# A change to a kernel

A Trainium2 kernel in raw Bass. Each change is traced through the code before it is run; then its result is given, and at the end why.

## The inputs

From the reference program:

~~~python
kernel_name = 'mk_conv_seq_d2_conv_nchw96_r4_490bd8'
~~~

The reference program's inputs, by name, type and shape:

~~~text
x: float32 [4, 24, 64, 64]
L0_conv_rpb_table: float32 [225, 3]
L0_conv_qkv_w: float32 [72, 24]
L0_conv_qkv_b: float32 [72]
L0_conv_proj_w: float32 [24, 24]
L0_conv_proj_b: float32 [24]
L0_conv_norm1_g: float32 [24]
L0_conv_norm1_b: float32 [24]
L0_conv_norm2_g: float32 [24]
L0_conv_norm2_b: float32 [24]
L0_conv_pin_w: float32 [126, 24]
L0_conv_dw_w: float32 [126, 1, 3, 3]
L0_conv_pout_w: float32 [24, 63]
L1_conv_w1: float32 [24, 24]
L1_conv_b1: float32 [24]
L1_conv_g1: float32 [24]
L1_conv_be1: float32 [24]
L1_conv_m1: float32 [24]
L1_conv_v1: float32 [24]
L1_conv_wg: float32 [48, 48]
L1_conv_bg: float32 [48]
L1_conv_gg: float32 [48]
L1_conv_beg: float32 [48]
L1_conv_mg: float32 [48]
L1_conv_vg: float32 [48]
L1_conv_w2: float32 [24, 48]
L1_conv_b2: float32 [24]
L1_conv_g2: float32 [24]
L1_conv_be2: float32 [24]
L1_conv_m2: float32 [24]
L1_conv_v2: float32 [24]
L1_conv_wf1: float32 [96, 24]
L1_conv_bf1: float32 [96]
L1_conv_wf2: float32 [24, 96]
L1_conv_bf2: float32 [24]
~~~

## The kernel

This version passes the check below. Parts that the changes do not touch are left out, as marked.

~~~python
from contextlib import ExitStack
import concourse.bass as bass
from concourse import mybir
F32 = mybir.dt.float32
F32R = mybir.dt.float32r
ALU = mybir.AluOpType
ACT = mybir.ActivationFunctionType
AX = mybir.AxisListType
B, C, H, W = 4, 24, 64, 64
NT = H * W
WS, SHIFT = 8, 4
NH, HD = 3, 8
HID = 63
BC = B * C
G2 = 2 * C
F4 = 4 * C
CH = 512
NCH = NT // CH
WT = WS * WS
NREG = 4
KX = BC + 1 + NREG
TOK = CH // 128
GR = TOK * 4
SPLIT = C // 2
STACKS = ((0, SPLIT), (SPLIT, C))
RS = 9 * SPLIT
MASKED = -100.0
LN_EPS, BN_EPS = 1e-5, 1e-5
PACK = {
# ... lines 30 to 41 left out
PACK_W = _at
PACK_LOADS = (0, PACK_AT["rpb"], PACK_AT["wproj"], PACK_W)
V_N1G, V_N1B = range(2)
(X_B1, X_G1, X_BE1, X_M1, X_V1, X_B2, X_G2, X_BE2, X_M2, X_V2, X_BF2, X_BNEPS) = range(12)
PAD = 128
VW = 2 * HD + 2
RING = 4
def build(nc, xw, xt, feat, pack, out):
    scratch = nc.dram_tensor("scratch", [B, PAD + C * NT + PAD], F32, kind="Internal").ap()
    with ExitStack() as ctx:
        def sb(stack, name, shape, dt=F32):
            return stack.enter_context(nc.sbuf_tensor(name, shape, dt))
        def sem(name):
            return ctx.enter_context(nc.semaphore(name))
        psum = ctx.enter_context(nc.psum_tensor("psum", [128, 8 * 512], F32))
        def bank(n, cols=512):
            return psum[:, 512 * n:512 * n + cols]
        pk = sb(ctx, "pk", [128, PACK_W])
# ... lines 60 to 79 left out
        mt = sb(until_y, "mt", [BC + 1, CH])
        def wt(name, c0=0, c1=None):
            r, c = PACK[name]
            a = PACK_AT[name]
            return pk[0:r, a + c0:a + (c if c1 is None else c1)]
        def vec(n):
            return wt("vecs", n, n + 1)
        def vec_x(n):
            return wt("vecs_x", n, n + 1)
        wca, wcb = wt("pina"), wt("pinb")
# ... lines 90 to 105 left out
        gf = sb(late, "gf", [F4, 2, B, CH])
# ... lines 107 to 112 left out
        yo = sb(graph, "yo", [128, 2, CH])
# ... lines 114 to 118 left out
        def stack(n, b):
            return ((sta[0:RS, 0, :], stb[0:RS, 0, :]), (sta[0:RS, 1, :], stb[0:RS, 1, :]),
                    (sta2[:, :], stb2[:, :]), (sta[0:RS, 0, :], stb[0:RS, 0, :]))[b][n]
# ... lines 122 to 153 left out
        h_doubled = sem("h_doubled")
        gg_ready, gf_ready, x1_zeroed = sem("gg_ready"), sem("gf_ready"), sem("x1_zeroed")
# ... lines 156 to 159 left out
        w2_made, x3_ready, wf1_made, wf2_made, yo_ready = (
            sem(n) for n in ("w2_made", "x3_ready", "wf1_made", "wf2_made", "yo_ready"))
        xj_in = [[sem(f"xj_in{n}{a}") for a in range(2)] for n in range(4)]
        stored = [sem(f"stored{par}") for par in range(2)]
        last_stored = [sem(f"last_stored{n}") for n in range(2)]
        S1, T1, S2, T2, SG, TG, BF = 0, 1, 2, 3, 4, 5, 6
        R1, RG, R2, ONE, SPARE = 9, 10, 11, 12, 13
        def col(n, rows=128):
            return small[0:rows, n:n + 1]
        def wait(eng, s, count):
            if isinstance(count, int) and count <= 0:
                return
            eng.wait_ge(s, count)
        def chunk(buf, n):
            return buf[:, bass.ts(n, CH)]
        def own_rows(p):
            return slice(64 * p, 64 * p + 64)
        def other_rows(p):
            return slice(64 * (1 - p), 64 * (1 - p) + 64)
        def identity_of(p, par):
            rows = other_rows(p)
            dst = stq[rows, par, p].rearrange("k w (j q) -> k (w j) q", q=WT)
            return dst, wt("eye", rows.start, rows.stop)[rows].unsqueeze(1).to_broadcast([64, 2 * WS, WT])
        def positions_of(p, par):
            rows = other_rows(p)
            dst = kmv[rows, par, p].rearrange("k w h n -> k w (h n)")
            return dst, wt("rpb")[rows].unsqueeze(1).to_broadcast([64, WS, NH * WT])
        def keys_of(p, h, par, at=7, w0=0, w1=WS):
            rows = own_rows(p)
            return (kmv[rows, par, p, w0:w1, h, :],
                    bank(at, WT * (w1 - w0))[rows].rearrange("k (w n) -> k w n", n=WT), wt("scales", h, h + 1)[rows])
        def queries_of(r, par, at=6, w0=0, w1=WS):
            p, j = divmod(r, 2)
            rows = slice(32 * r, 32 * r + 32)
            return (stq[rows, par, p, w0:w1, WT * j:WT * j + WT],
                    bank(at, WT * (w1 - w0))[rows].rearrange("k (w n) -> k w n", n=WT), wt("scales", 3, 4)[rows])
        FIRST_K, FIRST_Q = (7, 4), (6, 3)
        def x1_bank(m):
            return 5 if m < NCH - 3 else 6
        def y_count(par, b):
            return 16 * (1 if par else 3) * (b + 1)
        def x1_count(par, b):
            return 16 * 5 * (b + 1)
        def store_y(queue, m):
            b, i = divmod(m, 2)
            queue.wait_ge(y_ready, m + 1)
            tokens = scratch[b, PAD:PAD + C * NT].rearrange("(t c) -> t c", c=C)
            def rows_of(row, groups):
                part = tokens[W * row:W * (row + 8 * groups)]
                return part.rearrange("(g p k) c -> p g (k c)", g=groups, k=TOK)
            def half_of(row):
                return tokens[W * row:W * (row + 4)].rearrange("(p k) c -> p (k c)", k=TOK)
            done = y_stored[i]
            if i:
                queue.dma_start(rows_of(32 - SHIFT, 4), ytok[:, 1]).then_inc(done, 16)
            else:
                queue.dma_start(rows_of(8 - SHIFT, 3), ytok[:, 0, 1:4]).then_inc(done, 16)
                queue.dma_start(half_of(H - SHIFT), ytok[0:64, 0, 0]).then_inc(done, 16)
                queue.dma_start(half_of(0), ytok[64:128, 0, 0]).then_inc(done, 16)
        def load_stack(queue, b, n):
            c0, c1 = STACKS[n]
            for y in range(3):
                src = scratch[b]
                off = PAD + (y - 1) * W - 1 + c0 * NT
                src = bass.AP(src.tensor, src.offset + off, [[NT, c1 - c0], [1, 3], [1, NT]])
                queue.dma_start(stack(n, b)[y:RS:3], src).then_inc(stack_in[n][b], 16)
        out_rows = out.rearrange("b c h w -> (b c) (h w)")
        def x_of(c):
            return x1[:, c // 4, 8 * (c % 4):8 * (c % 4) + 8].rearrange("p r w -> p (r w)")
        def result_of(c, j, h):
            b, n = 2 * (c // 4) + j, 4 * h + c % 4
            rows = 64 * h + 32 * j
            return out_rows[C * b:C * b + C, n * CH:(n + 1) * CH], yo[rows:rows + C, c % 2, :]
        def store_last(queue, j, h):
            queue.wait_ge(yo_ready, NCH + h)
            queue.dma_start(*result_of(NCH - 1, j, h)).then_inc(last_stored[j], 16)
        OUT_AT = {16 * (n // 4) + 10 + 2 * (n % 4): n for n in range(NCH - 2)}
        GRAPH_AT = 21
        LATE = 26
        def conv_bank(u):
            return u % 4 if u < LATE else u % 2
        def bank_free(u):
            return u - 3 if u < LATE else u - 1
        def out_bank(n):
            return 4 if n < 4 else 2 if n < NCH - 1 else 1
        def first_bank(n):
            return 5 if n < 4 else 3 if n < NCH - 1 else 2
        def graph_bank(c):
            return 6 if c < 4 else 0
        def w2_bank(c):
            return 4 if c < 4 else 2
        def result_bank(c):
            return (4, 3, 2, 3)[c] if c < 4 else 3
        def gates_before_out(n):
            return 16 * (n // 4) + 10 + 2 * (n % 4)
        def place_xj(queue, c, a):
            queue.wait_ge(xj_ready, c + 1)
            for d in range(2):
                own, other = 64 * a + 32 * d, 64 * a + 32 * (1 - d)
                queue.dma_start(chunk(stacked[d], c)[other:other + C], xj[own:own + C, c % 4, :])\
                    .then_inc(xj_in[c % 4][a], 16)
        def place_of(u):
            b, k = divmod(u, NCH)
            return b, 4 * (k % 2) + k // 2
        block = ctx.enter_context(nc.Block())
        @block.sync
        def _(sp):
            p0, p1, p2, p3 = PACK_LOADS
            def load_tokens(m):
                if m >= RING:
                    sp.wait_ge(cen_ready, m - RING + 1)
                sp.dma_start(xtok[:, m % RING], xt[:, GR * C * m:GR * C * (m + 1)]).then_inc(x_in[m % RING], 16)
            def load_channels(m):
                if m >= RING:
                    sp.wait_ge(x1s_ready, m - RING + 1)
                sp.dma_start(xin[:, m % RING], chunk(xw, m)).then_inc(channels_in[m % RING], 16)
            def store_x1(m):
# ... lines 277 to 281 left out
                for g in range(4):
                    src = x1s[C * g:C * g + C, i]
                    def half(h):
                        return x1[64 * h + 32 * j:64 * h + 32 * j + C, pair]
                    if g == 0:
                        sp.dma_start(half(1 - i)[:, H // 2 - SHIFT:H // 2], src[:, 0:SHIFT]).then_inc(x1_stored[i], 16)
                        sp.dma_start(half(i)[:, 0:8 - SHIFT], src[:, SHIFT:8]).then_inc(x1_stored[i], 16)
                    else:
                        sp.dma_start(half(i)[:, 8 * g - SHIFT:8 * g + 8 - SHIFT], src).then_inc(x1_stored[i], 16)
            def wait_for_y(b):
                for par in range(2):
                    sp.wait_ge(y_stored[par], y_count(par, b))
# ... lines 294 to 323 left out
            wait_for_y(2)
            sp.wait_ge(scores_made, WS * NCH)
            load_stack(sp, 2, 0)
            load_stack(sp, 2, 1)
            store_x1(6)
            store_x1(7)
            wait_for_y(3)
            sp.wait_ge(conv_made, NCH)
            load_stack(sp, 3, 0)
            load_stack(sp, 3, 1)
            for c in (1, 2, 3, 5, 6, 7):
                place_xj(sp, c, 0)
            store_last(sp, 0, 0)
            store_last(sp, 1, 0)
            store_last(sp, 0, 1)
            for par in range(2):
                sp.wait_ge(stored[par], 16 * B * (NCH // 2 - par))
                sp.wait_ge(last_stored[par], 32)
        @block.gpsimd
        def _(pool):
            g = nc.gpsimd
            g.memset(col(ONE, 128), 1.0).then_inc(one_ready, 1)
            g.memset(stq[:, 0], 0.0).then_inc(queries_zeroed, 1)
            g.memset(val[:], 0.0).then_inc(values_zeroed, 1)
            pool.wait_ge(values_zeroed, 1)
            blocks = val.rearrange("k a t p j h c -> k (a t p j h) c")
            for w in range(2):
                l = g.memset(blocks[64 * w:64 * w + 64, :, 2 * HD + w:2 * HD + w + 1], 1.0)
            l.then_inc(value_ones, 1)
            pool.wait_ge(first_in, 16)
# ... lines 354 to 363 left out
            def centre(m):
                pool.wait_ge(sum_ready, m + 1)
                g.tensor_scalar(mean[:, :], sums[:, 0, :], 1.0 / C, None, ALU.mult).then_inc(mean_ready, 1)
                pool.wait_ge(mean_ready, m - 1)
                g.tensor_tensor(cen[:, m % 2], xtok[:, m % RING].rearrange("p (g c) -> p g c", c=C),
                                mean[:, :].unsqueeze(2).to_broadcast([128, GR, C]), ALU.subtract).then_inc(cen_ready, 1)
            def first_norm(m):
                pool.wait_ge(var_ready, m + 1)
                pool.wait_ge(xhat_ready, m)
                g.tensor_tensor(rstd[:, 0, :], var[:, 0, :], power[:, :], ALU.pow).then_inc(rstd_ready, 1)
                pool.wait_ge(rstd_ready, m + 1)
                pool.wait_ge(xs_turned, m)
                g.tensor_tensor(xhat[:, :, :].rearrange("p k (r c) -> p (k r) c", c=C), cen[:, m % 2],
                                rstd[:, 0, :].unsqueeze(2).to_broadcast([128, GR, C]), ALU.mult).then_inc(xhat_ready, 1)
            def second_norm(m):
# ... lines 379 to 393 left out
                g.tensor_tensor(ytok[:, par].rearrange("p g (k c) -> p k g c", c=C),
                                cen2[:, par].rearrange("p (k g) c -> p k g c", g=4),
                                wt("shift2").unsqueeze(1).unsqueeze(1).to_broadcast([128, TOK, 4, C]), ALU.add)\
                    .then_inc(y_ready, 1)
            def edges(b):
                for n in range(2):
                    image = stack(n, b).rearrange("k (h w) -> k h w", w=W)
                    pool.wait_ge(stack_in[n][b], 48)
                    def mask(part, side):
                        return g.tensor_scalar(part, part, wt("edge", side, side + 1), None, ALU.mult)
                    mask(image[:, 0, :], 2)
                    mask(image[:, H - 1, :], 3).then_inc(bordered[n], 1)
                    pool.wait_ge(bordered[n], b + 1)
                    mask(image[:, :, 0:1], 0)
                    mask(image[:, :, W - 1:W], 1).then_inc(edged[n], 1)
# ... lines 409 to 426 left out
                if m >= 2:
                    second_norm(m - 2)
                if m == 6:
                    edges(0)
            edges(1)
            second_norm(6)
            second_norm(7)
            edges(2)
            edges(3)
            for c in (1, 2, 3):
                place_xj(pool, c, 1)
            for c in range(NCH - 1):
                if c in (1, 3, 4):
                    place_xj(pool, 5 if c == 1 else c + 3, 1)
                pool.wait_ge(yo_ready, c + 1)
                for j in range(2):
                    for h in range(2):
                        pool.dma_start(*result_of(c, j, h)).then_inc(stored[c % 2], 16)
        @block.tensor
        def _(pe):
            mm = nc.tensor.matmul
            def first_qk():
                pe.wait_ge(xs_ready, 1)
                pe.wait_ge(rows_in, 16)
                for half in range(2):
                    part = slice(256 * half, 256 * half + 256)
                    mm(bank(FIRST_K[half], 256), wt("wk"), xs[:, 0, part], start=True, stop=True)                        .then_inc(first_k_made, 1)
                    mm(bank(FIRST_Q[half], 256), wt("wq"), xs[:, 0, part], start=True, stop=True)                        .then_inc(first_q_made, 1)
            def make_q(m):
                pe.wait_ge(xs_ready, m + 1)
                mm(bank(6), wt("wq"), xs[:, m % 2, :], start=True, stop=True).then_inc(q_made, 1)
            def make_k(m):
                wait(pe, x1s_ready, m - 2)
                mm(bank(7), wt("wk"), xs[:, m % 2, :], start=True, stop=True).then_inc(k_made, 1)
            def make_v(m, at=6):
                wait(pe, stq_ready, m)
                for t in range(TOK):
                    l = mm(bank(at)[:, BC * t:BC * t + BC], xs[:, m % 2, 128 * t:128 * t + 128], wt("wv"),
                           start=True, stop=True)
                l.then_inc(v_made, 1)
            def turn_xhat(m, at=6):
                pe.wait_ge(xhat_ready, m + 1)
                for k in range(TOK):
                    l = nc.tensor.transpose(bank(at)[0:BC, 128 * k:128 * k + 128], xhat[:, k, :], wt("eye"))
                l.then_inc(xs_turned, 1)
            def turn_x1(m):
                pe.wait_ge(x1s_ready, m + 1)
                at = x1_bank(m)
                rows = x1s[:, m % 2].rearrange("b r w -> b (r w)").rearrange("b (p k) -> b k p", k=TOK)
                for k in range(TOK):
                    l = nc.tensor.transpose(bank(at)[:, BC * k:BC * k + BC], rows[:, k, :],
                                            wt("eye", 0, BC)[0:BC])
                l.then_inc(x1_turned, 1)
            def scores(m, pair):
                t = 4 * m + pair
                if m == 0 and pair % 2 == 0:
                    pe.wait_ge(first_queries, pair // 2 + 1)
                    pe.wait_ge(first_keys, pair // 2 + 1)
                if m and pair == 0:
                    pe.wait_ge(stq_ready, m)
                    pe.wait_ge(kmv_ready, m)
                if m < 2 and pair == 0:
                    pe.wait_ge(consts_ready, m + 1)
                    pe.wait_ge((rpb_ready, positions_ready)[m], 1)
                wait(pe, diff_ready, t)
                for w in range(2):
                    s = bank(w, 2 * NH * WT)
                    for p in range(2):
                        l = mm(s[:, NH * WT * p:NH * WT * (p + 1)], stq[:, m % 2, p, 2 * pair + w, :],
                               kmv[:, m % 2, p, 2 * pair + w].rearrange("k h n -> k (h n)"), start=True, stop=True)
                    l.then_inc(scores_made, 1)
            def turn(t):
                pe.wait_ge(diff_ready, t + 1)
                wait(pe, probs_ready, t)
                for k in range(2 * NH):
                    l = nc.tensor.transpose(psum[:, 1024 + 128 * k:1024 + 128 * k + 128],
                                            diff[:, t % 2, k].rearrange("p w n -> p (w n)"), wt("eye"))
                l.then_inc(turned, 1)
            def mix(m, l):
                t, half = 4 * m + l, l // 2
                if l == 0:
                    pe.wait_ge(val_ready, m + 1)
                if l % 2 == 0:
                    wait(pe, ot_ready, 2 * m + half - 1)
                if l == 2:
                    wait(pe, cen2_ready, m - 1)
                pe.wait_ge(probs_ready, t + 1)
                o = bank(4 + half)
                for k in range(2 * NH):
                    p, h = divmod(k, NH)
                    at = VW * (6 * (l % 2) + k)
                    for j in range(2):
                        part = slice(128 * k + WT * j, 128 * k + WT * j + WT)
                        x = mm(o[WT * j:WT * j + WT, at:at + VW], pt[:, t % 2, part], val[:, m % 2, l, p, j, h, :],
                               start=True, stop=True)
                x.then_inc(mixed, 1)
            def turn_out(m):
                pe.wait_ge(ot_ready, 2 * m + 2)
                for k in range(TOK):
                    l = nc.tensor.transpose(bank(7)[0:BC, 128 * k:128 * k + 128], ot[:, m % 2, BC * k:BC * k + BC],
                                            wt("eye"))
                l.then_inc(out_turned, 1)
            def project(m):
                pe.wait_ge(mt_ready, m + 1)
                if m == 0:
                    pe.wait_ge(weights_in, 16)
                mm(bank(7)[0:BC], wt("wproj"), mt[:, :], start=True, stop=True).then_inc(projected, 1)
            def attend(m):
                last = m == NCH - 1
                for l in range(4):
                    t = 4 * m + l
                    if l < 2:
                        scores(m, l + 2)
                    elif not last:
                        scores(m + 1, l - 2)
                    if not last or l < 3:
                        turn(t + 1)
                    if l == 0 and not last:
                        make_k(m + 1)
                    if l == 1 and not last:
                        make_v(m + 1)
                    if l == 1 and m >= 2 and not last:
                        pe.wait_ge(ot_ready, 2 * m)
                        turn_x1(m - 2)
                    if l == 0 and last:
                        pe.wait_ge(cen2_ready, m - 2)
                        turn_x1(m - 2)
                    if last:
                        if l == 1:
                            turn_out(m - 1)
                        if l == 2:
                            project(m - 1)
                        if l == 3:
                            pe.wait_ge(cen2_ready, m - 1)
                            turn_x1(m - 1)
                    else:
                        if l == 2 and m >= 1:
                            turn_out(m - 1)
# ... lines 565 to 580 left out
            turn_xhat(1, 4)
            turn(0)
            scores(0, 1)
            make_q(1)
            for m in range(NCH):
                attend(m)
            def convolve(u):
                b, c = place_of(u)
                if u % NCH == 0:
                    pe.wait_ge(edged[0], b + 1)
                    pe.wait_ge(edged[1], b + 1)
                wait(pe, gated_ready, bank_free(u))
                mm(bank(conv_bank(u)), wca, chunk(stack(0, b), c), start=True, stop=False)
                mm(bank(conv_bank(u)), wcb, chunk(stack(1, b), c), start=False, stop=True).then_inc(conv_made, 1)
            def gated_out(n):
                pe.wait_ge(gated_ready, gates_before_out(n))
                wait(pe, x2_ready, n)
                for h in range(2):
                    l = mm(bank(out_bank(n))[own_rows(h)], wt("pout"), chunk(gated, 4 * h + n % 4), start=True, stop=True)
                l.then_inc(pout_made, 1)
            def first_product(n):
                pe.wait_ge(x2_ready, n + 1)
                if n < NCH - 1:
                    wait(pe, h_doubled, n)
                mm(bank(first_bank(n)), wt("w1"), x_of(n), start=True, stop=True).then_inc(w1_made, 1)
            def grapher_in_first(c):
                pe.wait_ge(shift_ready, 1)
                pe.wait_ge(h_ready, c + 1)
                wait(pe, gg_ready, c)
                for a in range(2):
                    mm(bank(graph_bank(c) + a), wt("wgh")[own_rows(a)], chunk(stacked[0], c)[own_rows(a)], start=True, stop=False)
            def grapher_in_rest(c):
                pe.wait_ge(xj_ready, c + 1)
                for a in range(2):
                    l = mm(bank(graph_bank(c) + a), wt("wgx")[own_rows(a)], xj[own_rows(a), c % 4, :], start=False, stop=True)
                l.then_inc(wg_made, 1)
            def grapher_in(c):
                for a in range(2):
                    pe.wait_ge(xj_in[c % 4][a], 32 * (c // 4 + 1))
                wait(pe, gg_ready, c)
                for d in range(2):
                    for a in range(2):
                        l = mm(bank(graph_bank(c) + a)[own_rows(d)], wt("wg", 64 * d, 64 * d + 64)[own_rows(a)],
                               chunk(stacked[d], c)[own_rows(a)], start=True, stop=True)
                l.then_inc(wg_made, 1)
            def grapher_out(c):
                wait(pe, x3_ready, c)
                if c == 4:
                    pe.wait_ge(yo_ready, 3)
                pe.wait_ge(gg_ready, c + 1)
                for a in range(2):
                    l = mm(bank(w2_bank(c))[own_rows(a)], wt("w2"), gg[:, c % 2, a, :], start=True, stop=True)
                l.then_inc(w2_made, 1)
            def mlp_in(c, slots=range(B)):
                pe.wait_ge(x3_ready, c + 1)
                if c == 0:
                    pe.wait_ge(gg_ready, 4)
                    pe.wait_ge(x3_ready, 4)
                if c == 1:
                    pe.wait_ge(yo_ready, 1)
                wait(pe, gf_ready, 2 * (c - 1) + slots[-1] // 2 + 1)
                for b in slots:
                    rows = slice(32 * b, 32 * b + 32)
                    l = mm(bank(4 + b)[0:F4], wt("wf1")[rows], x_of(c)[rows], start=True, stop=True)
                l.then_inc(wf1_made, 1)
            def mlp_out(c, halves=(0, 1)):
                if c == 0:
                    pe.wait_ge(gf_ready, 2)
                elif c < 3:
                    pe.wait_ge(h_doubled, NCH - 2 + c)
                else:
                    pe.wait_ge(yo_ready, c - 1 if c == 3 else c)
                for h in halves:
                    pe.wait_ge(gf_ready, 2 * c + h + 1)
                    for b in (2 * h, 2 * h + 1):
                        l = mm(bank(result_bank(c))[32 * b:32 * b + 32], wt("wf2"), gf[:, c % 2, b, :],
                               start=True, stop=True)
                    if h or c == NCH - 1:
                        l.then_inc(wf2_made, 1)
            pe.wait_ge(folded, 1)
            convolve(0)
            turn_out(7)
            convolve(1)
            project(7)
            convolve(2)
            pe.wait_ge(cen2_ready, NCH - 1)
            turn_x1(7)
            for u in range(3, B * NCH):
                convolve(u)
                if u == 9:
                    pe.wait_ge(cen2_ready, NCH)
                if u == 16:
                    mm(bank(7)[0:F4, 0:1], wt("wf1")[0:C], col(T2, C), start=True, stop=True).then_inc(shift_made, 1)
                if u in OUT_AT:
                    gated_out(OUT_AT[u])
# ... lines 676 to 685 left out
                if u == LATE:
                    mlp_in(0)
                if u == LATE + 2:
                    mlp_out(0)
            gated_out(6)
            mlp_in(1)
            gated_out(7)
            first_product(6)
            first_product(7)
            mlp_in(2)
            mlp_out(1)
            grapher_in_first(4)
            mlp_out(2)
            grapher_in_rest(4)
            mlp_in(3)
            for c in range(4, NCH - 1):
                grapher_out(c)
                grapher_in(c + 1)
                mlp_out(c - 1)
                mlp_in(c)
            grapher_out(7)
            mlp_out(6, (0,))
            mlp_in(7, range(2))
            mlp_in(7, range(2, B))
            mlp_out(6, (1,))
            mlp_out(7)
        @block.scalar
        def _(act):
            a = nc.scalar.activation
            def square(k, m):
                centred, consumed, done = ((cen_ready, ssq_ready, sqr_ready), (cen2_ready, ssq2_ready, sqr2_ready))[k]
                act.wait_ge(centred, m + 1)
                wait(act, consumed, m)
                a(sqr[:, k], (cen2 if k else cen)[:, m % 2], ACT.Square).then_inc(done, 1)
            def take_xs(m, at=6):
                act.wait_ge(xs_turned, m + 1)
                wait(act, v_made, m - 1)
                a(xs[0:BC, m % 2, :], bank(at)[0:BC], ACT.Identity, bias=vec(V_N1B), scale=vec(V_N1G))\
                    .then_inc(xs_ready, 1)
            def take_q(m):
                act.wait_ge(q_made, m)
                wait(act, scores_made, WS * (m - 1))
                if m < 2:
                    act.wait_ge(queries_zeroed, m + 1)
                for r in range(4):
                    dst, src, own = queries_of(r, m % 2)
                    l = a(dst, src, ACT.Copy, scale=own)
                l.then_inc(stq_ready, 1)
            def take_first_q():
                act.wait_ge(queries_zeroed, 1)
                for half in range(2):
                    act.wait_ge(first_q_made, half + 1)
                    for r in range(4):
                        dst, src, own = queries_of(r, 0, FIRST_Q[half], 4 * half, 4 * half + 4)
                        l = a(dst, src, ACT.Copy, scale=own)
                    l.then_inc(first_queries, 1)
            def take_k(m, p):
                act.wait_ge(k_made, m)
                wait(act, scores_made, WS * (m - 1))
                for h in range(NH):
                    dst, src, own = keys_of(p, h, m % 2)
                    l = a(dst, src, ACT.Copy, scale=own)
                if p:
                    l.then_inc(kmv_ready, 1)
            def take_v(m, at=6):
                act.wait_ge(v_made, m + 1)
                wait(act, mixed, 4 * (m - 1))
                if m < 2:
                    act.wait_ge(value_ones, 1)
                for w in range(2):
                    rows = slice(64 * w, 64 * w + 64)
                    dst = val[rows, m % 2].rearrange("k t p j h c -> k (t p j h) c")[:, :, HD * w:HD * w + HD]
                    l = a(dst, bank(at)[rows, 0:TOK * BC].rearrange("k (x d) -> k x d", d=HD), ACT.Copy)
                l.then_inc(val_ready, 1)
            def take_out(m):
                act.wait_ge(out_turned, m + 1)
                wait(act, projected, m)
                if m == 0:
                    act.wait_ge(filled, 1)
                a(mt[0:BC, :], bank(7)[0:BC], ACT.Copy).then_inc(mt_ready, 1)
            def exps(t):
                act.wait_ge(turned, t + 1)
                wait(act, mixed, t - 1)
                a(pt[:, t % 2, :], psum[:, 1024:1024 + 768], ACT.Exp).then_inc(probs_ready, 1)
            def attend(m):
                last = m == NCH - 1
# ... lines 772 to 794 left out
            act.wait_ge(first_in, 16)
            a(col(R1), vec_x(X_V1), ACT.Sqrt, bias=vec_x(X_BNEPS))
            a(col(R2), vec_x(X_V2), ACT.Sqrt, bias=vec_x(X_BNEPS))
            a(col(RG), wt("vecs_g", 4, 5), ACT.Sqrt, bias=vec_x(X_BNEPS)).then_inc(roots_ready, 1)
            a(col(SPARE + 1, 128), col(ONE, 128), ACT.Exp)
            take_xs(0)
# ... lines 801 to 811 left out
            for m in range(NCH):
                attend(m)
            def normed(n, part):
                act.wait_ge(w1_made, n + 1)
                a(chunk(stacked[part], n), bank(first_bank(n)), ACT.Identity, bias=col(T1), scale=col(S1))\
                    .then_inc((h_ready, h_doubled)[part], 1)
            def gelu_c(u):
                act.wait_ge(conv_made, u + 1)
                wait(act, gated_ready, u - 3)
                a(gel[:, u % 4, :], bank(conv_bank(u))[0:64], ACT.Gelu).then_inc(gelu_ready, 1)
            def gelu_g(c):
                wait(act, w2_made, c - 1)
                act.wait_ge(wg_made, c + 1)
                a(gg[:, c % 2], psum[:, 512 * graph_bank(c):512 * graph_bank(c) + 1024].rearrange("p (a n) -> p a n", a=2),
                  ACT.Gelu, bias=col(TG), scale=col(SG)).then_inc(gg_ready, 1)
            def gelu_f(c, half):
                if c == 0 and half == 0:
                    act.wait_ge(shift_ready, 1)
                act.wait_ge(wf1_made, c + 1 + (half if c == NCH - 1 else 0))
                wait(act, wf2_made, c - 1)
                a(gf[:, c % 2, 2 * half:2 * half + 2, :],
                  psum[0:F4, 2048 + 1024 * half:2048 + 1024 * half + 1024].rearrange("p (b n) -> p b n", b=2),
                  ACT.Gelu, bias=col(BF, F4)).then_inc(gf_ready, 1)
            act.wait_ge(folded, 1)
            square(1, 6)
            gelu_c(0)
            take_out(7)
            gelu_c(1)
            for u in range(2, B * NCH):
                gelu_c(u)
                if u == 3:
                    square(1, 7)
                if u == 4:
                    store_y(act, 6)
                if u == 7:
                    store_y(act, 7)
                if u - 1 in OUT_AT:
                    for part in range(2):
                        normed(OUT_AT[u - 1], part)
                if 0 <= u - GRAPH_AT < 4:
                    gelu_g(u - GRAPH_AT)
                if u in (LATE, LATE + 1):
                    gelu_f(0, u - LATE)
            gelu_f(1, 0)
            gelu_f(1, 1)
            for n in (6, 7):
                for part in range(2):
                    normed(n, part)
            gelu_f(2, 0)
            gelu_f(2, 1)
            gelu_g(4)
            gelu_f(3, 0)
            gelu_f(3, 1)
            for c in range(4, NCH):
                if c + 1 < NCH:
                    gelu_g(c + 1)
                gelu_f(c, 0)
                gelu_f(c, 1)
            store_last(act, 1, 1)
        @block.vector
        def _(dve):
            v = nc.vector
            def add_up(k, m):
                if k == 0:
                    dve.wait_ge(x_in[m % RING], 16 * (m // RING + 1))
                    wait(dve, cen_ready, min(m, 2))
                    wait(dve, mean_ready, m - 2)
                    src, done = xtok[:, m % RING].rearrange("p (g c) -> p g c", c=C), sum_ready
                else:
                    dve.wait_ge(x1_turned, m + 1)
                    wait(dve, cen2_ready, m)
                    src, done = bank(x1_bank(m))[:, 0:TOK * BC].rearrange("p (g c) -> p g c", c=C), sum2_ready
                v.tensor_reduce(sums[:, k, :], src, AX.X, ALU.add).then_inc(done, 1)
                return src
            def centre(k, m):
                src = add_up(k, m)
                summed, done, dst = ((sum_ready, cen_ready, cen), (sum2_ready, cen2_ready, cen2))[k]
                if k:
                    wait(dve, y_ready, m - 1)
                dve.wait_ge(summed, m + 1)
                v.scalar_tensor_tensor(dst[:, m % 2], sums[:, k, :].unsqueeze(2).to_broadcast([128, GR, C]), -1.0 / C,
                                       src, ALU.mult, ALU.add).then_inc(done, 1)
            def variance(k, m):
                squared_, summed, done, rooted = ((sqr_ready, ssq_ready, var_ready, rstd_ready),
                                                  (sqr2_ready, ssq2_ready, var2_ready, rstd2_ready))[k]
                dve.wait_ge(squared_, m + 1)
                v.tensor_reduce(squares[:, k, :], sqr[:, k], AX.X, ALU.add).then_inc(summed, 1)
                dve.wait_ge(summed, m + 1)
                wait(dve, rooted, m)
                v.tensor_scalar(var[:, k, :], squares[:, k, :], 1.0 / C, LN_EPS, ALU.mult, ALU.add).then_inc(done, 1)
            def first_normalise():
                dve.wait_ge(root_ready, 1)
                v.reciprocal(rstd[:, 0, :], rstd[:, 0, :]).then_inc(rstd_ready, 1)
                dve.wait_ge(rstd_ready, 1)
                v.tensor_tensor(xhat[:, :, :].rearrange("p k (r c) -> p (k r) c", c=C), cen[:, 0],
                                rstd[:, 0, :].unsqueeze(2).to_broadcast([128, GR, C]), ALU.mult)\
                    .then_inc(xhat_ready, 1)
            def subtract_max(t):
                slot = t % 2
                wait(dve, turned, t - 1)
                for w in range(2):
                    groups = bank(w, 2 * NH * WT).rearrange("p (g n) -> p g n", n=WT)
                    dve.wait_ge(scores_made, 2 * t + w + 1)
                    v.tensor_reduce(mx[:, slot, w, :], groups, AX.X, ALU.max).then_inc(max_ready, 1)
                    dve.wait_ge(max_ready, 2 * t + w + 1)
                    l = v.tensor_tensor(diff[:, slot, :, w, :], groups,
                                        mx[:, slot, w, :].unsqueeze(2).to_broadcast([128, 2 * NH, WT]), ALU.subtract)
                l.then_inc(diff_ready, 1)
            def divide(m, half):
                g = 2 * m + half
                dve.wait_ge(mixed, 2 * g + 2)
                o = bank(4 + half, 12 * VW).rearrange("p (n c) -> p n c", c=VW)
                v.reciprocal(rz[:, half], o[:, :, 2 * HD:VW]).then_inc(rz_ready, 1)
                dve.wait_ge(rz_ready, g + 1)
                wait(dve, out_turned, m - 1)
                v.tensor_tensor(ot[:, m % 2, 2 * BC * half:2 * BC * (half + 1)]
                                .rearrange("p (n w d) -> p n w d", w=2, d=HD),
                                o[:, :, 0:2 * HD].rearrange("p n (w d) -> p n w d", d=HD),
                                rz[:, half].unsqueeze(3).to_broadcast([128, 12, 2, HD]), ALU.mult).then_inc(ot_ready, 1)
            def residual(m):
                b, par = divmod(m, 2)
# ... lines 933 to 946 left out
            def attend(m):
                last = m == NCH - 1
                def ahead(l):
                    if not last or l < 2:
                        subtract_max(4 * m + l + 2)
# ... lines 952 to 972 left out
                if not last and m >= 1:
                    residual(m - 1)
            def take_first_k(half):
                dve.wait_ge(first_k_made, half + 1)
                for p in range(2):
                    for h in range(NH):
                        dst, src, own = keys_of(p, h, 0, FIRST_K[half], 4 * half, 4 * half + 4)
                        l = v.tensor_scalar(dst, src, own, None, ALU.mult)
                l.then_inc(first_keys, 1)
# ... lines 982 to 1013 left out
            def gate(u):
                b, c = place_of(u)
                dve.wait_ge(gelu_ready, u + 1)
                if b >= 2:
                    dve.wait_ge(pout_made, c % 4 + 1)
                v.tensor_tensor(gated[64 * (b % 2):64 * (b % 2) + 64, c * CH:(c + 1) * CH],
                                bank(conv_bank(u))[64:128], gel[:, u % 4, :], ALU.mult).then_inc(gated_ready, 1)
            def row_minima(n):
                v.tensor_reduce(wmin[:, 8 * n:8 * n + 8, :],
                                chunk(stacked[0], n).rearrange("p (r x q) -> p r q x", q=2, x=W // 2), AX.X, ALU.min)\
                    .then_inc(rows_ready, 1)
            def parity_minima(n):
# ... lines 1026 to 1037 left out
                if n < NCH - 3:
                    row_minima(n)
                if not first:
                    dve.wait_ge(hpart_ready, n + 1)
                    v.tensor_tensor(hmin[:, :, :], hmin[:, :, :], hpart[:, n % 2], ALU.min).then_inc(hmin_ready, 1)
                    dve.wait_ge(hmin_ready, 3 * (n // 4) + n % 4)
            def join_halves(pair):
                wait(dve, near_ready, 8 * pair)
                for h in range(2):
                    l = v.tensor_copy(hall[own_rows(h)], hmin[own_rows(1 - h)])
                l.then_inc(hcopied, 1)
                dve.wait_ge(hcopied, pair + 1)
                v.tensor_tensor(hall[:, :, :], hall[:, :, :], hmin[:, :, :], ALU.min).then_inc(hall_ready, 1)
                dve.wait_ge(hall_ready, pair + 1)
            def nearest(c):
                par = c % 2
                if c == 4:
                    dve.wait_ge(wg_made, 1)
                elif c > 4:
                    for a in range(2):
                        dve.wait_ge(xj_in[c % 4][a], 32)
                if c >= 5:
                    dve.wait_ge(rows_ready, c + 1)
                wait(dve, xj_ready, c - 1)
                for q in range(2):
                    wm = wmin[:, 8 * c:8 * c + 8, :].rearrange("p (r q) x -> p q r x", q=2)[:, q]
                    v.tensor_tensor(near[:, par].rearrange("p (r q) (w x) -> p q r w x", q=2, x=2)[:, q],
                                    hall[:, q, :].rearrange("p (w x) -> p w x", x=2).unsqueeze(1)
                                    .to_broadcast([128, 4, W // 2, 2]),
                                    wm.unsqueeze(2).to_broadcast([128, 4, W // 2, 2]), ALU.min)\
                        .then_inc(near_ready, 1)
                dve.wait_ge(near_ready, 2 * (c + 1))
                v.tensor_tensor(xj[:, c % 4, :], chunk(stacked[0], c), near[:, par].rearrange("p r w -> p (r w)"),
                                ALU.subtract).then_inc(xj_ready, 1)
            def second_residual(n):
                dve.wait_ge(pout_made, n + 1)
                if n % 4 == 0:
                    for par in range(2):
                        dve.wait_ge(x1_stored[par], x1_count(par, 2 * (n // 4) + 1))
                v.tensor_tensor(x_of(n), bank(out_bank(n)), x_of(n), ALU.add).then_inc(x2_ready, 1)
            def add_shortcut(c):
                dve.wait_ge(w2_made, c + 1)
                dve.wait_ge(w1_made, c + 1)
                v.scalar_tensor_tensor(x_of(c), bank(w2_bank(c)), col(S2), x_of(c), ALU.mult, ALU.add).then_inc(x3_ready, 1)
            def finish(c, rows=slice(0, 128), part=0):
                dve.wait_ge(wf2_made, c + 1 + part)
                wait(dve, stored[c % 2], 16 * B * (c // 2))
                v.tensor_scalar(yo[rows, c % 2, :], bank(result_bank(c))[rows], vec_x(X_BF2)[rows], None, ALU.add)\
                    .then_inc(yo_ready, 1)
            centre(1, 6)
            divide(7, 1)
            variance(1, 6)
            gate(0)
            residual(7)
            gate(1)
            gate(2)
            centre(1, 7)
            gate(3)
            variance(1, 7)
            for u in range(4, B * NCH):
                gate(u)
                if u == 17:
                    dve.wait_ge(shift_made, 1)
                    v.tensor_tensor(col(BF, F4), bank(7)[0:F4, 0:1], wt("bf1"), ALU.add).then_inc(shift_ready, 1)
                if u in OUT_AT:
                    second_residual(OUT_AT[u])
                if u - 2 in OUT_AT:
                    parity_minima(OUT_AT[u - 2])
                if u == GRAPH_AT - 3:
                    join_halves(0)
                    nearest(0)
                    nearest(1)
                if u in (GRAPH_AT - 2, GRAPH_AT - 1):
                    nearest(u - GRAPH_AT + 4)
                if 0 <= u - GRAPH_AT - 1 < 4:
                    add_shortcut(u - GRAPH_AT - 1)
                if u == LATE + 3:
                    finish(0)
            second_residual(6)
            row_minima(5)
            second_residual(7)
            parity_minima(6)
            parity_minima(7)
            join_halves(1)
            nearest(4)
            nearest(5)
            finish(1)
            finish(2)
            row_minima(6)
            add_shortcut(4)
            nearest(6)
            finish(3)
            row_minima(7)
            nearest(7)
            for c in range(5, NCH):
                add_shortcut(c)
                finish(c - 1)
            for h in range(2):
                finish(7, own_rows(h), h)
    return nc
def lay_out(a):
    import numpy as np
    f = np.float32
    def stack_rows():
        return [(slice(3 * z + y, RS, 9), y, z) for y in range(3) for z in range(3)]
    x = np.roll(a["x"], (WS - SHIFT, -SHIFT), axis=(2, 3))
    x = x.reshape(B, C, 2, 2, 2, WS, 4, 2, WS).transpose(0, 2, 3, 4, 6, 7, 1, 5, 8)
    xw = x.transpose(2, 3, 6, 0, 1, 4, 5, 7, 8).reshape(BC, NT)
    xt = x.transpose(3, 7, 8, 0, 1, 4, 2, 5, 6).reshape(128, NCH * GR * C)
    i, t, w, r, s = np.ogrid[0:2, 0:4, 0:2, 0:WS, 0:WS]
    below = (i == 0) & (w == 0) & (r >= WS - SHIFT)
    beyond = (t == 3) & (s >= WS - SHIFT)
    region = np.broadcast_to(2 * below + beyond, (2, 4, 2, WS, WS)).reshape(2 * CH)
    feat = np.zeros((1 + NREG, 2 * CH), f)
    feat[0] = 1.0
    for n in range(NREG):
# ... lines 1154 to 1156 left out
    for b in range(B):
        rows = slice(C * b, C * b + C)
        p["wq"][rows, 32 * b:32 * b + C] = qkv_w[0:C].T
        p["wk"][rows, 32 * b:32 * b + C] = qkv_w[C:2 * C].T
# ... lines 1161 to 1166 left out
        for r in range(NREG):
            at = 2 * (r // 2 if pair == 0 else 0) + (r % 2 if j == 1 else 0)
            p["wq"][BC + 1 + r, 32 * b + C + at] = 1.0
            p["wk"][BC + 1 + r, 32 * b + C + at] = -MASKED
# ... lines 1171 to 1181 left out
        cols = slice(64 * j, 64 * j + G2)
# ... lines 1183 to 1195 left out
    p["rpb"][:] = np.tile(a["L0_conv_rpb_table"][at].transpose(0, 2, 1).reshape(WT, NH * WT), (2, 1))
    p["eye"][:] = np.eye(128, dtype=f)
    for n, name in enumerate(["norm1_g", "norm1_b"]):
        p["vecs"][:, n] = np.tile(a["L0_conv_" + name], B)
# ... lines 1200 to 1202 left out
    for part in range(2):
# ... lines 1204 to 1209 left out
    for rows, y, z in stack_rows():
# ... lines 1211 to 1215 left out
def kernel(**inputs):
    import numpy as np
    import concourse.bacc as bacc
    from concourse.bass_utils import run_bass_kernel_spmd
    arrays = lay_out({name: np.asarray(value) for name, value in inputs.items()})
    nc = bacc.Bacc("TRN2", target_bir_lowering=False, num_devices=1)
    args = [nc.dram_tensor(n, v.shape, F32, kind="ExternalInput").ap() for n, v in arrays.items()]
    out = nc.dram_tensor("out", (B, C, H, W), F32, kind="ExternalOutput").ap()
    build(nc, *args, out)
    return run_bass_kernel_spmd(nc, [arrays], core_ids=[0]).results[0]["out"]
~~~

## The check

Each version is built for the chip and then run in the instruction-level simulator with its race detector on. The run must end, and the outputs must be finite and agree with the reference within bounds. A version can fail by a data race, a semaphore race, a deadlock, NaN or inf, wrong values, a read of memory that it has not written, or a refusal by the build. The simulator fills memory that was never written with NaN and refuses most reads of bytes that still belong to an earlier tile.

## Change 1, to the kernel above

~~~diff
--- before.py
+++ after.py
@@ -226,13 +226,14 @@
         out_rows = out.rearrange("b c h w -> (b c) (h w)")
         def x_of(c):
             return x1[:, c // 4, 8 * (c % 4):8 * (c % 4) + 8].rearrange("p r w -> p (r w)")
-        def result_of(c, j, h):
+        def result_of(c, j, h, cols=slice(0, CH)):
             b, n = 2 * (c // 4) + j, 4 * h + c % 4
             rows = 64 * h + 32 * j
-            return out_rows[C * b:C * b + C, n * CH:(n + 1) * CH], yo[rows:rows + C, c % 2, :]
-        def store_last(queue, j, h):
-            queue.wait_ge(yo_ready, NCH + h)
-            queue.dma_start(*result_of(NCH - 1, j, h)).then_inc(last_stored[j], 16)
+            return out_rows[C * b:C * b + C, n * CH + cols.start:n * CH + cols.stop], yo[rows:rows + C, c % 2, cols]
+        LAST = (slice(0, CH // 2), slice(CH // 2, CH))
+        def store_last(queue, j, q):
+            queue.wait_ge(yo_ready, NCH + 1 + q)
+            queue.dma_start(*result_of(NCH - 1, j, 1, LAST[q])).then_inc(last_stored[j], 16)
         OUT_AT = {16 * (n // 4) + 10 + 2 * (n % 4): n for n in range(NCH - 2)}
         GRAPH_AT = 21
         LATE = 26
@@ -243,13 +244,13 @@
         def out_bank(n):
             return 4 if n < 4 else 2 if n < NCH - 1 else 1
         def first_bank(n):
-            return 5 if n < 4 else 3 if n < NCH - 1 else 2
+            return 5 if n < 4 else 2 if n == NCH - 2 else 3
         def graph_bank(c):
             return 6 if c < 4 else 0
         def w2_bank(c):
             return 4 if c < 4 else 2
         def result_bank(c):
-            return (4, 3, 2, 3)[c] if c < 4 else 3
+            return (4, 2, 3, 3)[c] if c < 4 else 3
         def gates_before_out(n):
             return 16 * (n // 4) + 10 + 2 * (n % 4)
         def place_xj(queue, c, a):
@@ -333,12 +334,14 @@
             load_stack(sp, 3, 1)
             for c in (1, 2, 3, 5, 6, 7):
                 place_xj(sp, c, 0)
-            store_last(sp, 0, 0)
-            store_last(sp, 1, 0)
-            store_last(sp, 0, 1)
+            sp.wait_ge(yo_ready, NCH)
+            for j in range(2):
+                sp.dma_start(*result_of(NCH - 1, j, 0)).then_inc(last_stored[j], 16)
+            for q in range(2):
+                store_last(sp, 0, q)
             for par in range(2):
                 sp.wait_ge(stored[par], 16 * B * (NCH // 2 - par))
-                sp.wait_ge(last_stored[par], 32)
+                sp.wait_ge(last_stored[par], 48)
         @block.gpsimd
         def _(pool):
             g = nc.gpsimd
@@ -436,8 +439,11 @@
             for c in (1, 2, 3):
                 place_xj(pool, c, 1)
             for c in range(NCH - 1):
-                if c in (1, 3, 4):
-                    place_xj(pool, 5 if c == 1 else c + 3, 1)
+                if c == 1:
+                    place_xj(pool, 5, 1)
+                if c == 3:
+                    place_xj(pool, 6, 1)
+                    place_xj(pool, 7, 1)
                 pool.wait_ge(yo_ready, c + 1)
                 for j in range(2):
                     for h in range(2):
@@ -535,12 +541,12 @@
                 last = m == NCH - 1
                 for l in range(4):
                     t = 4 * m + l
+                    if not last or l < 3:
+                        turn(t + 1)
                     if l < 2:
                         scores(m, l + 2)
                     elif not last:
                         scores(m + 1, l - 2)
-                    if not last or l < 3:
-                        turn(t + 1)
                     if l == 0 and not last:
                         make_k(m + 1)
                     if l == 1 and not last:
@@ -600,8 +606,8 @@
                 l.then_inc(pout_made, 1)
             def first_product(n):
                 pe.wait_ge(x2_ready, n + 1)
-                if n < NCH - 1:
-                    wait(pe, h_doubled, n)
+                if n != NCH - 2:
+                    wait(pe, h_doubled, min(n, NCH - 2))
                 mm(bank(first_bank(n)), wt("w1"), x_of(n), start=True, stop=True).then_inc(w1_made, 1)
             def grapher_in_first(c):
                 pe.wait_ge(shift_ready, 1)
@@ -626,7 +632,7 @@
             def grapher_out(c):
                 wait(pe, x3_ready, c)
                 if c == 4:
-                    pe.wait_ge(yo_ready, 3)
+                    pe.wait_ge(yo_ready, 2)
                 pe.wait_ge(gg_ready, c + 1)
                 for a in range(2):
                     l = mm(bank(w2_bank(c))[own_rows(a)], wt("w2"), gg[:, c % 2, a, :], start=True, stop=True)
@@ -649,7 +655,7 @@
                 elif c < 3:
                     pe.wait_ge(h_doubled, NCH - 2 + c)
                 else:
-                    pe.wait_ge(yo_ready, c - 1 if c == 3 else c)
+                    pe.wait_ge(yo_ready, c)
                 for h in halves:
                     pe.wait_ge(gf_ready, 2 * c + h + 1)
                     for b in (2 * h, 2 * h + 1):
@@ -657,6 +663,13 @@
                                start=True, stop=True)
                     if h or c == NCH - 1:
                         l.then_inc(wf2_made, 1)
+            def mlp_last():
+                for q in range(2):
+                    pe.wait_ge(gf_ready, 2 * NCH + q)
+                    for b in (2, 3):
+                        l = mm(bank(result_bank(NCH - 1))[32 * b:32 * b + 32, LAST[q]], wt("wf2"), gf[:, 1, b, LAST[q]],
+                               start=True, stop=True)
+                    l.then_inc(wf2_made, 1)
             pe.wait_ge(folded, 1)
             convolve(0)
             turn_out(7)
@@ -704,11 +717,12 @@
                 mlp_out(c - 1)
                 mlp_in(c)
             grapher_out(7)
+            mlp_in(7, range(2))
             mlp_out(6, (0,))
-            mlp_in(7, range(2))
             mlp_in(7, range(2, B))
             mlp_out(6, (1,))
-            mlp_out(7)
+            mlp_out(7, (0,))
+            mlp_last()
         @block.scalar
         def _(act):
             a = nc.scalar.activation
@@ -824,13 +838,13 @@
                 act.wait_ge(wg_made, c + 1)
                 a(gg[:, c % 2], psum[:, 512 * graph_bank(c):512 * graph_bank(c) + 1024].rearrange("p (a n) -> p a n", a=2),
                   ACT.Gelu, bias=col(TG), scale=col(SG)).then_inc(gg_ready, 1)
-            def gelu_f(c, half):
+            def gelu_f(c, half, cols=slice(0, CH)):
                 if c == 0 and half == 0:
                     act.wait_ge(shift_ready, 1)
                 act.wait_ge(wf1_made, c + 1 + (half if c == NCH - 1 else 0))
                 wait(act, wf2_made, c - 1)
-                a(gf[:, c % 2, 2 * half:2 * half + 2, :],
-                  psum[0:F4, 2048 + 1024 * half:2048 + 1024 * half + 1024].rearrange("p (b n) -> p b n", b=2),
+                a(gf[:, c % 2, 2 * half:2 * half + 2, cols],
+                  psum[0:F4, 2048 + 1024 * half:2048 + 1024 * half + 1024].rearrange("p (b n) -> p b n", b=2)[:, :, cols],
                   ACT.Gelu, bias=col(BF, F4)).then_inc(gf_ready, 1)
             act.wait_ge(folded, 1)
             square(1, 6)
@@ -866,8 +880,13 @@
                 if c + 1 < NCH:
                     gelu_g(c + 1)
                 gelu_f(c, 0)
-                gelu_f(c, 1)
-            store_last(act, 1, 1)
+                if c + 1 < NCH:
+                    gelu_f(c, 1)
+                else:
+                    for q in range(2):
+                        gelu_f(c, 1, LAST[q])
+            for q in range(2):
+                store_last(act, 1, q)
         @block.vector
         def _(dve):
             v = nc.vector
@@ -1079,10 +1098,10 @@
                 dve.wait_ge(w2_made, c + 1)
                 dve.wait_ge(w1_made, c + 1)
                 v.scalar_tensor_tensor(x_of(c), bank(w2_bank(c)), col(S2), x_of(c), ALU.mult, ALU.add).then_inc(x3_ready, 1)
-            def finish(c, rows=slice(0, 128), part=0):
+            def finish(c, rows=slice(0, 128), cols=slice(0, CH), part=0):
                 dve.wait_ge(wf2_made, c + 1 + part)
                 wait(dve, stored[c % 2], 16 * B * (c // 2))
-                v.tensor_scalar(yo[rows, c % 2, :], bank(result_bank(c))[rows], vec_x(X_BF2)[rows], None, ALU.add)\
+                v.tensor_scalar(yo[rows, c % 2, cols], bank(result_bank(c))[rows, cols], vec_x(X_BF2)[rows], None, ALU.add)\
                     .then_inc(yo_ready, 1)
             centre(1, 6)
             divide(7, 1)
@@ -1124,16 +1143,17 @@
             finish(1)
             finish(2)
             row_minima(6)
+            nearest(6)
             add_shortcut(4)
-            nearest(6)
-            finish(3)
             row_minima(7)
             nearest(7)
+            finish(3)
             for c in range(5, NCH):
                 add_shortcut(c)
                 finish(c - 1)
-            for h in range(2):
-                finish(7, own_rows(h), h)
+            finish(7, own_rows(0))
+            for q in range(2):
+                finish(7, own_rows(1), LAST[q], 1 + q)
     return nc
 def lay_out(a):
     import numpy as np
~~~

### Trace

1. The hunks in order.
- `result_of` gains `cols`; `store_last(queue, j, q)` waits `yo_ready >= NCH+1+q` and stores half-columns of h=1.
- `first_bank`: n=6 goes from bank 3 to 2, n=7 from 2 to 3. `result_bank`: c=1 goes 3 to 2, c=2 goes 2 to 3.
- SP tail: two h=0 stores after `yo_ready >= 8`, then q stores; `last_stored` target 48.
- Pool: `place_xj(7,1)` moves from c==4 to c==3.
- PE attend: `turn(t + 1)` now precedes `scores`.
- `first_product`: waits on `h_doubled` change. `grapher_out(4)`: `yo_ready` 3 to 2. `mlp_out(3)`: `yo_ready` 2 to 3. New `mlp_last`; the tail is reordered.
- ACT: `gelu_f` gains `cols`; the last half is split; the stores are split.
- DVE: `finish` gains `cols`; `nearest(6)`, `row_minima(7)`, `nearest(7)` move ahead; the last finish is three pieces.

2. PE attend. Does `turn(t+1)` before the scores form a cycle? `turn(t+1)` waits `diff_ready >= t+2` and `probs_ready >= t+1`. Diff of tile t+1 needs `scores_made` up to 2(t+1)+2, so scores of tile t+1.
In attend(m), l=0, the scores issued are tile t+2; tile t+1 was issued one trip earlier, or by `scores(0, 1)` in the prologue for t=0. The new `turn` therefore needs nothing from the scores now behind it. `probs_ready >= t+1` comes from `exps(t)`, needing `turned >= t+1` (issued earlier) and `mixed >= t-1` (mix(t-2), earlier).

3. The DVE side of that. Scores of t+2 wait `diff_ready >= t+2`, the same value that `turn(t+1)` already waits for. DVE `ahead(l)` does `subtract_max(4m+l+2)`, which waits `turned >= t+1` for tile t+2: satisfied by `turn(t)`, earlier. Could ACT block before `exps(t)` on work behind the scores? ACT's attend is partly left out. `take_k(m+1)` needs `make_k(m+1)`, issued after both in either order. `exps(t)` sits before whatever needs the scores only if ACT's order permits; the only score-dependent ACT waits are `scores_made >= WS*(m-1)`.
For `take_q(m+1)` or `take_k(m+1)` that is 8m, all scores of m-1, issued long before. If they name m+2, the count is 8(m+1), all scores of tile block m, finished at l=1 (pair 3). `take_q(m+2)` at l=1 would then precede `exps`; but `q_made` of m+2 follows in PE order from the unprinted part. `take_k` needs `k_made`, likewise behind. ACT attend is left out (lines 772 to 794) and is not guessed at.
PSUM: scores use banks 0 and 1, `turn` writes from column 1024, banks 2 and 3. No bank changes owner.

4. first_product and banks 2, 3 on PE. The PE tail after the loop is gated_out(6) (bank 2), mlp_in(1) (banks 4 to 7), gated_out(7) (bank 1), first_product(6) (now bank 2), first_product(7) (now bank 3), mlp_in(2), mlp_out(1) (bank 2), grapher_in_first(4) (banks 0, 1), mlp_out(2) (bank 3), rest(4), mlp_in(3).
first_product(6) overwrites bank 2, which `second_residual(6)` reads. Its wait `x2_ready >= 7` closes that read. It now skips `h_doubled`. Among bank 2's other users is convolve for u<26, u=22 being the last; its gate and gelu are covered by `gated_out(6)`'s `gates_before_out(6)` = 16+10+4 = 30.
For c=3, `w2_bank(3)` is 4, and `result_bank(0)` is 4, so neither uses bank 2.

5. first_product(7), bank 3: waits `x2_ready >= 8` and `h_doubled >= 6`. The previous bank-3 users are conv u=23 (gated early) and `first_bank(4)`, `first_bank(5)`, which are 3. `normed(5, 1)` raises `h_doubled` to 6 (n=0..5 each once), so bank 3 is free. `first_product(6)` at bank 2 does not collide with `first_product(5)` on 3. ACT issues normed(4), (5) at u-1 = 26 and 28, before the tail. No circular wait.
gated_out(7) writes bank 1 with conv u%2 = 1, last u=31; `gates_before_out(7)` = 32 covers it.

6. mlp_out(1), bank 2: waits `h_doubled >= NCH-2+1 = 7`, meaning normed(6) has read bank 2 through both parts. With `first_bank(6)=2` this fits. mlp_out(2), bank 3: `h_doubled >= 8`, normed(7) done, and bank 3 is its bank. Both fit the swap.
ACT order: gelu_f(1,*), normed(6), normed(7), gelu_f(2,*). mlp_out(1) also needs `gf_ready >= 4`, available.

7. grapher_out(4), bank 2: waits `yo_ready >= 2`, i.e. finish(0), finish(1). finish(1) reads bank 2 now. Closed. Also `x3_ready >= 4` and `gg_ready >= 5`.
mlp_out(3), bank 3: waits `yo_ready >= 3`, finish(2) done reading bank 3. mlp_out(4) waits 4, finish(3) done with bank 3. Closed for c=3..7 with `yo_ready >= c`.

8. DVE reordering, deadlock question. PE sequence from here: mlp_in(3); c=4: grapher_out(4), grapher_in(5), mlp_out(3), mlp_in(4); c=5: grapher_out(5), grapher_in(6), mlp_out(4), mlp_in(5); and so on.
DVE: finish(1), finish(2), row_minima(6), nearest(6), add_shortcut(4), row_minima(7), nearest(7), finish(3), add_shortcut(5), finish(4), ...
nearest(6) waits `xj_in[2][a] >= 32`, the slot's first placement (c=2): SP and Pool place c=2 early. `rows_ready >= 7` needs seven row_minima: 0..4 inside parity_minima (n<5), row_minima(5), (6). `xj_ready >= 5` holds. Nothing waits on PE output.
nearest(7) waits `xj_in[3]` for c=3: placed on both queues before the loops.

9. Does nearest(6) overwrite xj slot 2 while grapher_in(2) reads it? Slot 2 is read by place_xj(2), whose completion is the wait. PE's grapher_in(2) reads `stacked`, not xj; only c=0 and c=4 read xj directly, slot 0. Slots 2 and 3 close. Near par: nearest(6) writes near[0], last read by nearest(4), closed by `xj_ready >= 5`; nearest(7) waits `xj_ready >= 6`.
Does place_xj(c) write `stacked[d]` rows read elsewhere? It writes other-half rows, and the waits are unchanged in the queue; row_minima(7) reads `chunk(stacked[0], 7)` before place 7, which waits `xj_ready >= 8`, behind row_minima(7) through `rows_ready >= 8`. Whether those rows hold normed data or are meant to be replaced is as before.

10. Pool order. Loop c=1: place 5 waits `xj_ready >= 6`, nearest(5), before finish(1): fine. c=3: place 6, then place 7 waits `xj_ready >= 8`, before Pool waits `yo_ready >= 4`. nearest(7) on DVE is before finish(3). DVE must get there without Pool's c=3 stores: between lie finish(2) (`stored[0]` needs 64: c=0's four stores, Pool's c=0 trip), row_minima, and add_shortcut(4), needing `w2_made >= 5`.
grapher_out(4) needs `yo_ready >= 2` and gg(4), which needs wg(4): available. finish(3) needs `stored[1] >= 64`, Pool's c=1 stores. Before that, Pool's c=2 trip needs `yo_ready >= 3`. No cycle.
finish(3) waits `wf2_made >= 4`: mlp_out(3) behind grapher_in(5), which waits `xj_in[1]` 64, placed in Pool's c=1 trip and by SP in order. Closed.

11. add_shortcut(5): `w2_made >= 6`. grapher_out(5) waits `x3_ready >= 5` (add_shortcut(4) done) and gg(5). PE reaches it after mlp_out(3) and mlp_in(4) (`gf_ready >= 2*3+2 = 8`, gelu_f(3,1), ACT's order before c=4). Before it on DVE is finish(3), needing mlp_out(3). No cycle. gelu_g(5) needs `w2_made >= 4`, `wg_made >= 6`. Fine.

12. Tail. PE: grapher_out(7), mlp_in(7, 0..1), mlp_out(6,(0,)), mlp_in(7, 2..3), mlp_out(6,(1,)), mlp_out(7,(0,)), mlp_last.
mlp_in(7, range(2)): `x3_ready >= 8` and `gf_ready >= 2*6+0+1 = 13`, gelu_f(6,0). Does x3_ready 8 depend on mlp_out(6), now behind? DVE: add_shortcut(7) precedes finish(6), and follows finish(5), which needs mlp_out(5), issued at loop c=6. Closed. `wf1_made` becomes 8.
Second mlp_in: `gf_ready >= 14`; `wf1_made` 9.
mlp_out(6,(0,)): `yo_ready >= 6`, finish(5). Half 0 for c=6 increments nothing; (1,) raises `wf2_made` to 7.

13. gelu_f(7,0): `wf1_made >= 8`, `wf2_made >= 6`, raises `gf_ready` to 15. gf slot 1 was read by mlp_out(5), `wf2_made` 6: closed. gelu_f(7,1,q): `wf1_made >= 9`; `gf_ready` 16 and 17.
mlp_out(7,(0,)): `gf_ready >= 15`, `yo_ready >= 7` (finish(6) has read bank 3), `wf2_made` 8. mlp_last q=0: `gf_ready >= 16`; q=1: 17. `wf2_made` 9, 10. The counts match their producers: 14 before c=7, then 15, 16, 17.

14. PSUM conflict question in that tail. All c=7 results sit in bank 3. finish(7, own_rows(0)) reads bank 3 partitions 0..63 after `wf2_made >= 8` while mlp_last q=0 writes partitions 64..127 of bank 3: different quadrants, which the Trainium skill's PSUM page says may be accessed together.
But finish(7, own_rows(1), LAST[0], 1) waits `wf2_made >= 9` and reads bank 3 partitions 64..127, columns 0..255, while PE's mlp_last q=1 needs only `gf_ready >= 17` and writes partitions 64..127, columns 256..511 of the same bank. Does anything order these two?

15. PE q=1 waits on ACT alone; ACT waits `wf1_made >= 9` and `wf2_made >= 6`. Nothing waits for `yo_ready >= 10`. The DVE read and the PE write share bank 3, quadrants 2 and 3, unordered. The page "PSUM" says collision goes by bank and quadrant, not by address, disjoint columns included. On time, q=0's matmuls start after gelu q=0, and gelu q=1 runs over 2x256 columns meanwhile, then q=1's matmuls write while the DVE may be reading 256 columns: overlap is plausible.
Does the passing kernel itself do such a thing? Its first QK splits use separate banks for halves: `FIRST_K, FIRST_Q = (7, 4), (6, 3)`, which suggests that halves of one bank were avoided. `turn_xhat` and `mix` also guard by bank: half 0 and half 1 take banks 4 and 5, and in `mix` l%2==1 writes the bank only before divide reads. `scores` writes bank w under `diff_ready`.

16. ACT-side of the split: gelu_f(7,1,q=0) reads banks 6, 7 while PE writes bank 3 only. The AP `[:, :, cols]` is a legal 3-D read. yo writes: finish(7) slot 1, `stored[1] >= 16*4*3 = 192`, from c=1,3,5: correct. SP's final `stored[0]` 256 and `stored[1]` 192 are unchanged. `last_stored[j]`: one h=0 plus two q stores = 48, correct. Stores wait `yo_ready` 8, 9, 10. Row h=0 finish makes 8: correct.

17. Weighing. Every wait count closes, and no cycle appears in the printed lines. The one opening is step 15: bank 3, partitions 64..127, PE write of columns 256..511 against DVE read of columns 0..255, with no semaphore between. The bytes are disjoint, so a byte-level view would let it through; the check counts a bank conflict as a race. The forecast is a data race, with a pass as the alternative if the conflict is judged by bytes or the two do not overlap in time.

Verdict before the run: it fails with a data race (chance of passing: 30 in 100).

### Result

The version failed with a data race.

~~~text
PsumBankConflict: PSUM bank conflict (core 0): DVE READ(psum) and the earlier PE WRITE(psum) both use PSUM bank 3, partitions 64-95, and nothing orders them: the earlier instruction is PE instruction #1060 and engine DVE is only synchronized with PE instructions through #1059.
Prior Instruction I-1954 :  PE Matmult wait:S[gf_ready]>=17 out=[dt.float32@psum_set+263936:[[4096, 32], [1, 256]]] in=[dt.float32@gf_set+3328:[[4096, 96], [1, 256]], dt.float32@pk_set+2092:[[2124, 96], [1, 32]]] start_tensor_calc=True stop_tensor_calc=True tile_size=(128, 32) tile_position=(0, 64) 
Current Instruction I-3378 : DVE TensorScalarPtr wait:S[stored1]>=192 out=[dt.float32@yo_set+66048:[[1024, 64], [1, 256]]] in=[dt.float32@psum_set+263680:[[4096, 64], [1, 256]], dt.float32@pk_set+136437:[[2124, 64], [1, 1]]] op0=AluOpType.add reverse0=False op1=AluOpType.bypass reverse1=False apply_transpose=False is_tensor_scalar_addr=False is_scalar_tensor_tensor=False is_tensor_tensor_scan=False negate_second_output=False  update:S[yo_ready]++1
~~~

## Trying a fix

Steps 14 and 15 found this fault. PE I-1954 (#1060, `gf_ready` 17) is the q=1, b=2 matmul of `mlp_last`; DVE I-3378 is `finish` on `LAST[0]`, covered only through #1059. A repair must separate the banks; bank 2 is free since `x3_ready >= 8`, and needs no added wait.

~~~diff
--- before.py
+++ after.py
@@ -250,6 +250,6 @@
         def w2_bank(c):
             return 4 if c < 4 else 2
-        def result_bank(c):
-            return (4, 2, 3, 3)[c] if c < 4 else 3
+        def result_bank(c, q=0):
+            return (4, 2, 3, 3)[c] if c < 4 else 3 - q
         def gates_before_out(n):
             return 16 * (n // 4) + 10 + 2 * (n % 4)
@@ -668,5 +668,5 @@
                     pe.wait_ge(gf_ready, 2 * NCH + q)
                     for b in (2, 3):
-                        l = mm(bank(result_bank(NCH - 1))[32 * b:32 * b + 32, LAST[q]], wt("wf2"), gf[:, 1, b, LAST[q]],
+                        l = mm(bank(result_bank(NCH - 1, q))[32 * b:32 * b + 32, LAST[q]], wt("wf2"), gf[:, 1, b, LAST[q]],
                                start=True, stop=True)
                     l.then_inc(wf2_made, 1)
@@ -1102,5 +1102,5 @@
                 dve.wait_ge(wf2_made, c + 1 + part)
                 wait(dve, stored[c % 2], 16 * B * (c // 2))
-                v.tensor_scalar(yo[rows, c % 2, cols], bank(result_bank(c))[rows, cols], vec_x(X_BF2)[rows], None, ALU.add)\
+                v.tensor_scalar(yo[rows, c % 2, cols], bank(result_bank(c, part // 2))[rows, cols], vec_x(X_BF2)[rows], None, ALU.add)\
                     .then_inc(yo_ready, 1)
             centre(1, 6)
~~~

The q=1 matmuls write bank 2 while the DVE reads q=0 from bank 3. Only part 2 of `finish` selects bank 2, after `wf2_made >= 10`. The last bank 2 reader, `add_shortcut(7)`, raises `x3_ready` to 8, which PE awaits in `mlp_in(7)`. Columns, waits and counts stay unchanged. The remaining risk is a later fault in the split stores that the first stop hid; their targets of 48 add up, so a pass is likely. Chance of passing: 92 in 100.

The patched version passed the check.

The pass confirms that separate banks for the two column halves remove the conflict; nothing was run on a chip. The patch cures the fault, adds no wait and gives up no part of the change. "A repair must separate the banks" is too strong: a PE wait for `yo_ready >= 9` before q=1 would also order the accesses, at the cost of their overlap. "Only part 2 of `finish` selects bank 2" is false: `finish(1)` reads bank 2 too.

## Why change 1 failed

The deciding rule, from the Trainium skill's PSUM page and the check's message, is that two engines are kept apart by bank × 32-partition quadrant, disjoint columns included. Before the change the last result was split by partitions, hence by quadrants, and PE wrote each quadrant once. On a chip, overlapping accesses would harm: the page gives `PSUM_COLLISION`, status 1004, and wrong data. This kernel on a chip: not run.

The trace in hindsight. Steps 14 and 15 decided it and reached the real cause.

Step 15 is false in "Nothing waits for `yo_ready >= 10`": `store_last(queue, j, 1)` waits for NCH + 1 + 1 = 10 on SP and ACT, as step 16 itself implies. The same step is also wrong to name `turn_xhat` as split into halves over banks 4 and 5: it writes all its transposes into the one bank `at` and, as printed, waits for `xhat_ready` alone. Of the two, only `mix` picks its bank by half. The q=0 read raises `yo_ready` to 9, and what is missing is a PE wait for that value or a second bank.

Step 3 leaves ACT's `attend` open because its lines are left out. Step 17's doubt whether the check judges by bytes is settled: it judges by bank and partitions. The patched version keeps the reordered `turn`, the bank swap and the moved `nearest` calls, so those raise nothing in the simulator. The trace named no second fault, and the run of the patched version showed none.

To carry over. When a PSUM result is split so that one engine accesses one part while another engine accesses the other, check that the two parts lie in different banks or different 32-partition quadrants, or that a wait orders the two accesses. Disjoint columns do not separate them.
